# A change to a kernel

A Trainium2 kernel in raw Bass. Each change is traced through the code before it is run; then its result is given, and at the end why.

## The inputs

From the reference program:

~~~python
kernel_name = 'mk_recurrent_d2_jaxref_r8_9a9610'
~~~

The reference program's inputs, by name, type and shape:

~~~text
L0_attn_x: float32 [8, 512, 128]
L0_attn_W_dq: float32 [64, 128]
L0_attn_W_uq: float32 [128, 64]
L0_attn_W_dkv: float32 [64, 128]
L0_attn_W_uk: float32 [128, 64]
L0_attn_W_uv: float32 [128, 64]
L0_attn_W_o: float32 [128, 128]
L0_ffn_w1: float32 [8, 128, 64]
L0_ffn_b1: float32 [8, 64]
L0_ffn_w2: float32 [8, 64, 128]
L0_ffn_b2: float32 [8, 128]
L0_ffn_centroids: float32 [8, 128]
L0_ffn_w_route: float32 [8, 128]
L1_attn_Wk: float32 [64, 128]
L1_attn_bk: float32 [64]
L1_attn_Wv: float32 [128, 128]
L1_attn_bv: float32 [128]
L1_attn_Wq: float32 [64, 128]
L1_attn_bq: float32 [64]
L1_attn_gamma: float32 [128]
L1_attn_beta: float32 [128]
L1_ffn_weight: float32 [128, 128]
~~~

## The kernel

This version passes the check below. Parts that the changes do not touch are left out, as marked.

~~~python
from contextlib import ExitStack
import concourse.bass as bass
from concourse import mybir
ALU = mybir.AluOpType
ACT = mybir.ActivationFunctionType
F32 = mybir.dt.float32
BF16 = mybir.dt.bfloat16
AX_X = mybir.AxisListType.X
P = 128
HEADS, HD = 16, 8
EXPERTS, HID = 8, 64
DS = 64
VK = 128 + DS
LR = 0.01
LN_EPS = 1e-5
NORM_EPS = 1e-12
NEG = -1e30
PARTS = 3
QUAD = 32
STACK_DMAS, WRITE_DMAS = 6, 6
# ... lines 21 to 26 stand in the diff
UNITS = 10
ONES = 1 + 0x3F80 / 2 ** 23
LEVELS = 7
SQ = 32
IN_SQUARE = 4
A_PIECES = ("xnt", "q", "k", "logits", "gt", "m_rows0", "h0", "h1", "h2", "h3", "v", "gb0", "gb1", "gb2", "gb3", "m_rows1", "out")
C0_PIECES = ("c_xn2t", "c_kt", "c_vk", "c_gram", "lev_a1", "lev_a2", "lev_a3", "lev_a4", "lev_a5", "lev_a6",
             "lev_d1", "lev_d2", "lev_d3", "lev_d4", "lev_d5", "c_u0", "c_u1", "c_u2", "c_u3", "c_r1", "c_r2", "c_r3", "c_y0", "c_y1", "c_y2")
# ... lines 35 to 71 left out
PLAN_SECOND = ("load_x", "ln1_stats", "ln1_rstd", "ln1_norm", "xnt", "q", "k", "stacks0", "stacks1")
PLAN_NEXT = ("rn", "logits", "gates", "gate_norm", "gt", "h0", "h1", "h2", "h3", "gelu", "v", "m_parts0", "m_rows0", "m_parts1")
PLAN_OLDER = ("c_u3", "c_y3", "c_out")
PLAN_CURRENT = ("gb0", "gb1", "gb2", "gb3", "out", "pv0", "pv1", "pv2", "yt", "x1", "m_rows1", "zero_state")
SEQUENCES = 8
class SecondLayer:
    TILES3, TILES2 = 10, 5
    def __init__(self, tiles3, tiles2, vk, squares, small, banks):
# ... lines 80 to 83 left out
        self.diag, self.inv_sq, self.invT_sq, self.a_sq = (squares4[:, n, :].rearrange("p (i c) -> p i c", c=SQ) for n in range(4))
# ... lines 85 to 91 left out
class Seq:
    def __init__(self, c):
        self.c, self.parity = c, c % 2
    def count(self, per, k):
        return self.c * per + k
def head_of(grp, hh):
    return FH * (grp // FILLS) + FILLS * hh + grp % FILLS
def iteration(second, nxt, cur, prev, older, plan=PLAN):
    for step in range(1 + max(at[0] for at in plan)):
        for u in range(UNITS):
            if step < GROUPS:
                yield "unit", (cur, nxt, step, u)
            for name in plan.get((step, u), []):
# ... lines 105 to 110 left out
                of = second if name in PLAN_SECOND else nxt if name in PLAN_NEXT else \
                    cur if name in PLAN_CURRENT or name.startswith("last:") else older if name in PLAN_OLDER else prev
                name = name.removeprefix("last:").removeprefix("prev:")
                if of is not None:
                    yield name, (of, step) if name in ("pv0", "pv1") else (of, step - 1) if name in ("pv2", "yt") else (of,)
# ... lines 116 to 125 left out
def numbers(pieces, last_apart=False):
    table, count = {}, [0, 0]
    for piece, at in schedule():
        if piece in pieces:
            own = int(last_apart and at[0].c == SEQUENCES - 1)
            table[at[0].c, piece] = count[own]
            count[own] += 1
# ... lines 133 to 135 left out
def after(eng, sem, value):
    if value > 0:
        eng.wait_ge(sem, value)
def two_layers(nc, x_in, W_dq, W_uq, W_dkv, W_uk, W_uv, W_o, w1_in, b1_in, w2_in, b2_in, cent_in, route_in,
               Wk_in, bk_in, Wv_in, bv_in, Wq_in, bq_in, gamma_in, beta_in, sign_in, out):
    SEQS, TOK, D = x_in.shape
    NT = TOK // P
# ... lines 143 to 146 left out
    with ExitStack() as ctx:
        def sb(name, shape, dt=F32):
            return ctx.enter_context(nc.sbuf_tensor(name, shape, dt))
# ... lines 150 to 153 left out
        ps_s = psum("ps_s", [P, 2, 512])
        ps_e = psum("ps_e", [P, 2, 512])
# ... lines 156 to 160 left out
        identb = sb("identb", [P, P], BF16)
        negmask = sb("negmask", [P, P], BF16)
        eye_sq = sb("eye_sq", [P, SQ])
        low_sq = sb("low_sq", [P, SQ])
        up_sq = sb("up_sq", [P, IN_SQUARE, SQ])
        strict = sb("strict", [P, P])
        pick = sb("pick", [MAXROW, NC, P], BF16)
# ... lines 168 to 173 stand in the diff
        uqT = sb("uqT", [QL, P])
        oT = sb("oT", [P, P])
        wqeT = sb("wqeT", [P, P])
        keffT = sb("keffT", [KVL, P])
        veff = sb("veff", [KVL, P])
        w_q = sb("w_q", [P, P])
        w_k = sb("w_k", [P, P])
# ... lines 181 to 192 left out
        b2p = sb("b2p", [MAXROW, PARTS, P], BF16)
# ... lines 194 to 204 left out
        qst = [sb(f"qst{p}", [P, HEADS, TOK], BF16) for p in range(2)]
        kst = [sb(f"kst{p}", [P, HEADS, TOK], BF16) for p in range(2)]
        vaug = sb("vaug", [P, NT, HEADS, 32])
# ... lines 208 to 212 left out
        xnT = [sb(f"xnT{p}", [P, TOK]) for p in range(2)]
# ... lines 214 to 216 left out
        parts = [sb(n, [P, PARTS, TOK], BF16) for n in ("qparts", "kparts")]
        rest = [xn[:, :, :].rearrange("p i d -> p (i d)"), sb("krest", [P, TOK])[:, :]]
# ... lines 219 to 229 left out
        gparts = sb("gparts", [P, NT, PARTS, QUAD], BF16)
        gT = sb("gT", [MAXROW, TOK], BF16)
        hid = sb("hid", [P, NC, TOK])
        tG = sb("tG", [P, TOK])
        cand = sb("cand", [P, NT, HEADS, 3])
        nm = sb("nm", [P, NT, HALF_HEADS])
        nmrest = sb("nmrest", [P, NT, HALF_HEADS])
        mparts = sb("mparts", [P, NT, PARTS, 32], BF16)
        mrow = sb("mrow", [PARTS * 32, TOK], BF16)
        prob = sb("prob", [P, UNITS, 512])
        yT = sb("yT", [P, TOK])
# ... lines 241 to 245 left out
        body = SecondLayer([tile3(sb(f"second{n}", [P, TOK])[:, :]) for n in range(SecondLayer.TILES3)],
                           [sb(f"second_flat{n}", [P, TOK])[:, :] for n in range(SecondLayer.TILES2)],
                           sb("vk", [P, NT, VK])[:, :, :], [sb(n, [P, P])[:, :] for n in ("rhs", "u_sb", "state")], small,
                           (ps_c0[:, :], ps_c1[:, :]))
        done = [t[:, 2 * n:2 * n + 2, :].bitcast(F32) for t in (qst[0], kst[0]) for n in range(HEADS // 2)]
        small = [[None, sb(f"last_{n}", shape)] for n, shape in (
            ("stats", [P, NT, 6]), ("mv", [P, NT, 2]), ("vare", [P, 2, NT]), ("rstd", [P, 2, NT]))]
        last = SecondLayer([t.rearrange("p a (x d) -> p (a x) d", d=P) for t in done[:SecondLayer.TILES3]],
                           [t.rearrange("p a c -> p (a c)") for t in done[SecondLayer.TILES3:SecondLayer.TILES3 + SecondLayer.TILES2]],
                           parts[0][:, :, :].rearrange("p r q -> p (r q)").bitcast(F32).rearrange("p (i d) -> p i d", i=NT),
                           [rest[1][:, P * n:P * n + P] for n in range(3)], small, (ps_s[:, 0, :], ps_s[:, 1, :]))
# ... lines 257 to 263 stand in the diff
        s_filled s_emptied e_filled e_emptied
        stats0 stats1 mv0 mv1 var0 var1 rstd0 rstd1 norm0 norm1 norm2
        ss_ready ssm_ready rn_ready hi_ready mid_ready parts_ready
        cos_ready top_ready keep_ready dlt_ready ex_ready gm_ready gsum_ready grec_ready gate_ready
        ghi_ready grest_ready gmid_ready gparts_ready gelu_ready tg_ready
        nm_ready mhi_ready mrest_ready mmid_ready mparts_ready
        rden_ready attg_ready x1_ready y3_filled early_ready sy_ready
        diag_ready dtmp_ready inv1_ready invt_ready pair_ready blocks_ready turned_ready tf_ready syg_ready out_ready""".split()
        S = {n: sem(n) for n in names}
        second_names = """c0_filled c0_emptied c1_filled c1_emptied stats1 mv1 var1 rstd1 norm1 norm2
        diag_ready dtmp_ready inv1_ready invt_ready pair_ready blocks_ready turned_ready tf_ready syg_ready out_ready stored""".split()
        body.S = S
        last.S = {n: sem("last_" + n) for n in second_names}
# ... lines 277 to 281 left out
        def half(t, lv, a):
            return t[:, :, :].rearrange("p i (n a w) -> p i n a w", a=2, w=1 << lv)[:, :, :, a, :]
        def half_bank(bank, lv, a):
            return bank[:, :].rearrange("p (i n a w) -> p i n a w", i=NT, a=2, w=1 << lv)[:, :, :, a, :]
        def bcast(ap, axis, n):
            ap = ap.unsqueeze(axis)
            shape = list(ap.shape)
            shape[axis] = n
            return ap.to_broadcast(shape)
        def run(pieces):
            for name, at in schedule():
                if name in pieces:
                    pieces[name](*at)
# ... lines 295 to 300 left out
        loads = [
            (w2s[:, :, :], w2_in.rearrange("(c a) f d -> (a f) c d", a=2))] + [
            (b2f[QUAD * r:QUAD * r + PARTS * EXPERTS, :], bcast(b2_in, 0, PARTS)) for r in range(PARTS)] + [
# ... lines 304 to 313 left out
        def _(sp):
            sp.dma_start(xn[:, :, :], x_view[0]).then_inc(S["x_loaded"], 16)
            for dst, src in q_loads:
                sp.dma_start(dst, src).then_inc(S["q_loaded"], 16)
            for dst, src in k_loads:
                sp.dma_start(dst, src).then_inc(S["k_loaded"], 16)
            sp.dma_start(att[:, :, :], x_view[1]).then_inc(S["second_loaded"], 16)
            sp.dma_start(w1s[:, :, :], w1_in.rearrange("e d f -> d e f")).then_inc(S["expert_loaded"], 16)
            sp.wait_ge(S["small_zeroed"], 1)
            for dst, src in zero_loads + loads:
                sp.dma_start(dst, src).then_inc(S["loaded"], 16)
            def dram(view, b):
                return view[b.c]
            def load_residual(b):
                after(sp, S["x1_ready"], b.count(1, 0))
                sp.dma_start(x_res[:, :, :], dram(x_view, b)).then_inc(S["res_loaded"], 16)
            def load_x(b):
                sp.wait_ge(S["parts_ready"], b.count(2, -1))
                sp.dma_start(xn[:, :, :], dram(x_view, b)).then_inc(S["x_loaded"], 16)
            def write_parts(b, n):
                after(sp, S[f"stack_loaded1_{b.parity}"], 16 * STACK_DMAS * (b.c // 2))
                if b.c == 0 and n == 0:
                    return
                tensors = (0, 1) if b.c == 0 else (n,)
                for r, ready in enumerate(("hi_ready", "mid_ready", "parts_ready")):
                    for t in tensors:
                        sp.wait_ge(S[ready], b.count(2, t + 1))
                        to = (q_scratch[b.parity][:, r], k_scratch[b.parity][r])[t]
                        sp.dma_start(to.rearrange("d h q -> h d q"), parts[t][:, r, :]).then_inc(S["scratch_written"], 16)
            def load_stacks(b, half):
                heads = slice(HALF_HEADS * half, HALF_HEADS * (half + 1))
                span = slice(HALF_HEADS * TOK * half, HALF_HEADS * TOK * (half + 1))
                loaded = S[f"stack_loaded{half}_{b.parity}"]
                after(sp, S["e_filled"], b.count(GROUPS * UNITS, GROUPS * UNITS * (half - 3) // 2))
                sp.wait_ge(S["scratch_written"], 16 * b.count(WRITE_DMAS, WRITE_DMAS))
# ... lines 349 to 360 stand in the diff
                sp.dma_start(max_scratch, mrow[:, :]).then_inc(S["mscratch_written"], 16)
                sp.wait_ge(S["mscratch_written"], b.count(32, 16 * half + 16))
# ... lines 363 to 368 stand in the diff
                sp.wait_ge(S["ones_ready"], 1)
                for p in range(2):
                    sp.dma_start(kst[p][PAIRS:SROWS, :, :], bcast(ones_bf[:, :], 1, HEADS)).then_inc(S["ones_loaded"], 16)
            def c_out(b):
                r, o = second_layer(b)
                if b.c == SEQS - 1:
                    return store_last(b, slice(NT - 1, NT), 2)
                sp.wait_ge(r.S["out_ready"], o.count(1, 1))
                sp.dma_start(dram(out_view, b), r.out_sb[:, :, :]).then_inc(r.S["stored"], 16)
            def store_last(b, tiles, n):
                sp.wait_ge(last.S["out_ready"], n)
                sp.dma_start(dram(out_view, b)[:, tiles, :], last.out_sb[:, tiles, :]).then_inc(last.S["stored"], 16)
            run({"gb0": load_residual, "load_x": load_x, "q": lambda b: write_parts(b, 0), "k": lambda b: write_parts(b, 1),
                     "stacks0": lambda b: load_stacks(b, 0), "stacks1": lambda b: load_stacks(b, 1),
                     "m_rows0": lambda b: m_rows(b, 0), "m_rows1": lambda b: m_rows(b, 1), "late_loads": load_late, "c_out": c_out,
                     "early_out": lambda b: store_last(b, slice(0, NT - 1), 1)})
            sp.wait_ge(body.S["stored"], 16 * (SEQS - 1))
            sp.wait_ge(last.S["stored"], 32)
        @block.gpsimd
        def _(pool):
            g = nc.gpsimd
            steps = [0]
            def chain(ins):
                steps[0] += 1
                ins.then_inc(S["mask_step"], 1)
                pool.wait_ge(S["mask_step"], steps[0])
# ... lines 395 to 397 left out
            g.tensor_copy(identb[:, :], ident[:, :]).then_inc(S["const_ready"], 1)
# ... lines 399 to 401 left out
            g.memset(halfpow[:, :, :], -0.5).then_inc(S["small_zeroed"], 1)
            chain(g.memset(body.state, 0.0))
            chain(g.memset(ones_row[:, :], 1.0))
            g.memset(ones_bf[:, :], 1.0).then_inc(S["ones_ready"], 1)
            def constants():
                chain(g.memset(negmask[:, :], 0.0))
                chain(g.affine_select(out=negmask[:, :], in_=negmask[:, :], compare_op=ALU.is_ge, fill=NEG, base=0,
                                      pattern=[[-1, P]], channel_multiplier=1))
                for n, t in enumerate((wkT[:, 0:DS], wqT[:, 0:DS])):
                    g.memset(t, 0.0).then_inc(S["const_ready"], 1)
                    pool.wait_ge(S["const_ready"], n + 2)
# ... lines 413 to 415 left out
                g.memset(gT[:, :], 0.0).then_inc(S["const_ready"], 1)
# ... lines 417 to 420 left out
            def masks():
                chain(g.memset(vaug[:, :, :, :], 0.0))
                for odd in range(FILLS):
                    chain(g.memset(vaug[:, :, odd:HEADS:FILLS, FW * odd + HD:FW * odd + HD + 1], 1.0))
                chain(g.memset(pick[:, :, :], 0.0))
                for r in range(PARTS):
                    chain(g.affine_select(out=pick[:, :, :].rearrange("p c (a f) -> p c a f", a=2),
                                          in_=pick[:, :, :].rearrange("p c (a f) -> p c a f", a=2),
                                          compare_op=ALU.not_equal, fill=1.0, base=-EXPERTS * r,
# ... lines 430 to 435 stand in the diff
                full = body.hn
                low = full[:, 0, :].rearrange("p (n a) -> p n a", a=2)[:, :, 0]
                chain(g.memset(full[:, :, :], 0.0))
                chain(g.memset(low, 1.0))
                chain(g.affine_select(out=low, in_=low, compare_op=ALU.is_equal, fill=0.0, base=-1,
                                      pattern=[[-2, P // 2]], channel_multiplier=1))
                for n in range(P // SQ):
                    sq = slice(SQ * n, SQ * n + SQ)
# ... lines 444 to 455 left out
                for n in range(P // SQ):
                    sq = slice(SQ * n, SQ * n + SQ)
# ... lines 458 to 487 left out
            def token_norms(b):
# ... lines 489 to 491 left out
                after(pool, S["norm1"], NT * (b.c - 1))
                after(pool, S["cos_ready"], b.count(1, 0))
                g.tensor_tensor(rn[:, :], ssm[:, :], halfpow[:, 0, :], ALU.pow).then_inc(S["rn_ready"], 1)
            def gates(b):
                pool.wait_ge(S["gate_ready"], b.count(1, 1))
                def rows(n):
                    return gparts[:, :, :, EXPERTS * n:EXPERTS * (n + 1)]
                g.tensor_copy(rows(0), bcast(gate[:, :, :], 2, PARTS)).then_inc(S["ghi_ready"], 1)
# ... lines 500 to 502 left out
                g.tensor_copy(rows(1), bcast(grest[:, :, :], 2, PARTS)).then_inc(S["gmid_ready"], 1)
                pool.wait_ge(S["gmid_ready"], b.count(1, 1))
                g.tensor_tensor(rows(2), bcast(grest[:, :, :], 2, PARTS), rows(1), ALU.subtract).then_inc(S["gparts_ready"], 1)
            def m_parts(b, half):
                H = HALF_HEADS
                pool.wait_ge(S["nm_ready"], b.count(2, half + 1))
                if half:
# ... lines 510 to 513 left out
                pool.wait_ge(S["mhi_ready"], b.count(2, half + 1))
                g.tensor_tensor(nmrest[:, :, :], nm[:, :, :], mparts[:, :, 0, 0:H], ALU.subtract).then_inc(S["mrest_ready"], 1)
                pool.wait_ge(S["mrest_ready"], b.count(2, half + 1))
                g.tensor_copy(mparts[:, :, 1, 0:H], nmrest[:, :, :]).then_inc(S["mmid_ready"], 1)
                pool.wait_ge(S["mmid_ready"], b.count(2, half + 1))
# ... lines 519 to 529 left out
            def c_gram(b):
                r, o = second_layer(b)
                pool.wait_ge(r.S["diag_ready"], o.count(P // SQ, P // SQ))
                g.tensor_tensor(r.a_sq, r.diag, bcast(low_sq[:, :], 1, NT), ALU.mult).then_inc(r.S["dtmp_ready"], 1)
                pool.wait_ge(r.S["dtmp_ready"], o.count(1, 1))
                g.tensor_tensor(r.inv_sq, bcast(eye_sq[:, :], 1, NT), r.a_sq, ALU.subtract).then_inc(r.S["inv1_ready"], 1)
                g.tensor_tensor(r.pair_up[:, 0, :, :], r.diag, bcast(up_sq[:, 0, :], 1, NT), ALU.mult).then_inc(r.S["pair_ready"], 1)
# ... lines 537 to 539 left out
            def c_out(b):
# ... lines 541 to 550 left out
                g.tensor_tensor(r.out_sb[:, :, :], x1[b.parity][:, :, :], r.syg[:, :, :], ALU.add).then_inc(r.S["out_ready"], 1)
            def c_ffn(b):
# ... lines 553 to 559 left out
                g.tensor_tensor(last.out_sb[:, :, :], x1[b.parity][:, :, :], last.syg[:, :, :], ALU.add).then_inc(S["early_ready"], 1)
# ... lines 561 to 571 left out
        def _(pe):
            mm, tr = nc.tensor.matmul, nc.tensor.transpose
            pe.wait_ge(S["const_ready"], 1)
            done = [0]
            def prep(ins):
                done[0] += 1
                ins.then_inc(S["prep_pe"], 1)
            def ready(n):
                pe.wait_ge(S["prep_out"], n)
            def before_maxima():
                pe.wait_ge(S["const_ready"], 4)
                keep_busy(8)
            def keep_busy(n):
                for _ in range(n):
                    mm(ps_e[:, 1, :].rearrange("p (a c) -> p a c", c=P), identb[:, :], bcast(identb[:, :], 1, 4), start=True, stop=True,
                       skip_group_check=True)
# ... lines 588 to 603 left out
            def prepare():
                pe.wait_ge(S["loaded"], LOADED)
# ... lines 606 to 609 left out
                pe.wait_ge(S["expert_loaded"], 16)
# ... lines 611 to 624 left out
            def settle():
                pe.wait_ge(S["masks_ready"], 2)
                pe.wait_ge(S["ones_loaded"], 32)
# ... lines 628 to 636 left out
            def tok(i):
                return slice(i * P, (i + 1) * P)
            def xnt(b):
                a_fill(b, "xnt")
                pe.wait_ge(S["norm0"], b.count(NT, NT))
                for i in range(NT):
                    last = tr(ps_a[:, tok(i)], x_tile(b)[:, i, :], ident[:, :])
# ... lines 644 to 646 left out
            def qk(b, n):
                bank = ps_a
                if b.c == 0 and n == 1:
                    bank = ps_v
# ... lines 651 to 653 left out
                mm(bank[:, :], (w_q, w_k)[n][:, :], xnT[b.parity][:, :], start=True, stop=True).then_inc(S["a_filled"], 1)
                if b.c == 0 and n == 1:
                    keep_busy(3)
            def v(b):
# ... lines 658 to 660 left out
                for i in range(NT):
                    last = mm(ps_a[:, tok(i)], xnT[b.parity][:, tok(i)], w_v[:, :], start=True, stop=True)
                last.then_inc(S["a_filled"], 1)
            def logits(b):
# ... lines 665 to 667 left out
                for i in range(NT):
                    last = mm(ps_a[:, 16 * i:16 * i + 16], xnT[b.parity][:, tok(i)], rwT[:, :], start=True, stop=True)
                last.then_inc(S["a_filled"], 1)
            def gt(b):
                a_fill(b, "gt")
                pe.wait_ge(S["gparts_ready"], b.count(1, 1))
                for i in range(NT):
                    last = tr(ps_a[:, :].bitcast(BF16)[0:MAXROW, tok(i)],
                              gparts[:, i, :, :].rearrange("p r e -> p (r e)"), identb[:, :])
                last.then_inc(S["a_filled"], 1)
            def h(b, c):
                a_fill(b, f"h{c}")
                mm(ps_a[:, :], w1s[:, 2 * c:2 * c + 2, :].rearrange("p e f -> p (e f)"), xnT[b.parity][:, :], start=True, stop=True)\
# ... lines 681 to 683 left out
            def gb(b, c):
                a_fill(b, f"gb{c}")
                mm(ps_a[:, :], pick[:, c, :], gT[:, :], start=True, stop=True).then_inc(S["a_filled"], 1)
            def out_piece(b):
                a_fill(b, "out")
                pe.wait_ge(S["b2_ready"], PARTS)
                for i in range(NT):
                    for c in range(NC):
                        mm(ps_a[:, tok(i)], hid[:, c, tok(i)], w2s[:, c, :], start=(i == 0 and c == 0), stop=False,
                           skip_group_check=True)
                    last = mm(ps_a[:, tok(i)], gT[:, tok(i)], b2s[:, :], start=False, stop=True, skip_group_check=True)
                last.then_inc(S["a_filled"], 1)
            def m_rows(b, half):
                a_fill(b, f"m_rows{half}")
                pe.wait_ge(S["mparts_ready"], b.count(2, half + 1))
                for i in range(NT):
                    last = tr(ps_a[:, :].bitcast(BF16)[0:PARTS * 32, tok(i)],
                              mparts[:, i, :, :].rearrange("p r h -> p (r h)"), identb[:, :])
                last.then_inc(S["a_filled"], 1)
            def unit(cur, nxt, grp, u):
                if nxt is not None:
                    s_unit(nxt, grp, u)
                if cur is not None:
                    e_unit(cur, grp, u)
                else:
                    keep_busy(1)
            def e_unit(b, grp, u):
                q, k = qst[b.parity], kst[b.parity]
                bank = u % 2
                after(pe, S["e_emptied"], b.count(GROUPS * UNITS, UNITS * grp + u - 1))
                if grp % 2 == 0 and u == 0:
# ... lines 715 to 730 stand in the diff
                bank = u % 2
                after(pe, S["s_emptied"], b.count(GROUPS * UNITS, UNITS * grp + u - 1))
# ... lines 733 to 745 stand in the diff
                if piece == 0:
                    after(pe, S["v_emptied"], b.count(2 * FILLS, 2 * (grp // FILLS)))
                    if grp == 0:
                        pe.wait_ge(S["v_ready"], b.count(1, 1))
                        pe.wait_ge(S["a_emptied"], A_NUMBER[b.c, "v"] + 1)
                pe.wait_ge(S["e_emptied"], b.count(GROUPS * UNITS, UNITS * grp + (4, 8, 10)[piece]))
                for j, u0, at in (((0, 0, 0),), ((1, 4, 0), (3, 4, 384)), ((2, 8, 0),))[piece]:
                    for hh in range(GH):
                        u, o = (u0 + hh, at) if j != 2 else (u0 + hh // 2, 256 * (hh % 2))
                        last = mm(ps_v[32 * hh:32 * hh + 32, P * j:TOK], vaug[:, j, head_of(grp, hh), :],
                                  prob[:, u, o:o + TOK - P * j], start=(j == 0 and grp % FILLS == 0),
                                  stop=(j == 2 and grp % FILLS == FILLS - 1), skip_group_check=True)
                last.then_inc(S["pv_used"], 1)
            def yt(b, grp):
                if grp % FILLS < FILLS - 1:
                    return
                pe.wait_ge(S["v_emptied"], b.count(2 * FILLS, 2 * (grp // FILLS) + 1))
                for i in range(NT):
                    last = tr(ps_v[:, tok(i)], yT[:, tok(i)], ident[:, :])
                last.then_inc(S["yt_filled"], 1)
            def c_xn2t(b):
# ... lines 767 to 769 left out
                for i in range(NT):
                    last = tr(r.ps_c0[:, tok(i)], r.xn2[:, i, :], ident[:, :])
                last.then_inc(r.S["c0_filled"], 1)
            def c_ht(b):
# ... lines 774 to 776 left out
                for i in range(NT):
                    last = tr(r.ps_c1[:, tok(i)], r.hn[:, i, :], ident[:, :])
                last.then_inc(r.S["c1_filled"], 1)
            def c_kt(b):
# ... lines 781 to 783 left out
                mm(r.ps_c0[:, :], wkT[:, :], r.hT[:, :], start=True, stop=True).then_inc(r.S["c0_filled"], 1)
            def c_qt(b):
                r, o = second_layer(b)
                c1_fill(b, "c_qt")
                mm(r.ps_c1[:, :], wqT[:, :], r.hT[:, :], start=True, stop=True).then_inc(r.S["c1_filled"], 1)
            def c_vk(b):
                r, o = second_layer(b)
                for bank, fill, filled, n in ((r.ps_c0, c0_fill, "c0_filled", "c_vk"), (r.ps_c1, c1_fill, "c1_filled", "c_vk")):
                    fill(b, n)
                    for m in range(2):
                        i = m if bank is r.ps_c0 else 2 + m
                        last = mm(bank[:, VK * m:VK * (m + 1)], r.hT[:, tok(i)], wvk[:, :], start=True, stop=True)
                    last.then_inc(r.S[filled], 1)
            def c_gram(b):
                r, o = second_layer(b)
                c0_fill(b, "c_gram")
                for i in range(NT):
                    last = mm(r.ps_c0[:, tok(i)], r.kT[:, tok(i)], r.kT[:, tok(i)], start=True, stop=True)
                last.then_inc(r.S["c0_filled"], 1)
                c1_fill(b, "c_gram")
                for i in range(NT):
                    last = mm(r.ps_c1[:, tok(i)], r.kT[:, tok(i)], r.qT[:, tok(i)], start=True, stop=True)
                last.then_inc(r.S["c1_filled"], 1)
            def squares(bank, lhsT, rhs, at):
                for i in range(NT):
                    for row, col in at:
                        last = mm(bank[SQ * col:SQ * col + SQ, SQ * i:SQ * i + SQ], lhsT(row, col, i), rhs[SQ * row:SQ * row + SQ, i, :],
                                  start=True, stop=True, skip_group_check=True)
# ... lines 812 to 815 left out
            H = 2 * SQ
            def lev_a(b, lv):
# ... lines 818 to 827 left out
                else:
                    pe.wait_ge(r.S["blocks_ready"], blocks_moved(b))
                    pe.wait_ge(r.S["turned_ready"], o.count(P // SQ, P // SQ))
                    for i in range(NT):
                        last = mm(r.ps_c0[H:P, H * i:H * i + H], r.gram[0:H, i, H:P], r.inv_lo[0:H, i, :], start=True, stop=True,
                                  skip_group_check=True)
# ... lines 834 to 837 left out
            def lev_d(b, lv):
# ... lines 839 to 851 left out
                else:
                    for i in range(NT):
                        last = mm(r.ps_c1[0:H, H * i:H * i + H], r.a_hi[H:P, i, :], r.invT[H:P, i, H:P], start=True, stop=True,
                                  skip_group_check=True)
# ... lines 856 to 868 left out
            def c_r(b, c):
                r, o = second_layer(b)
                c0_fill(b, f"c_r{c}")
                mm(r.ps_c0[:, 0:P], r.kT[:, tok(c)], r.state[:, :], start=True, stop=True).then_inc(r.S["c0_filled"], 1)
# ... lines 873 to 882 left out
            def c_y(b, c):
# ... lines 884 to 887 left out
                if c < NT - 1:
                    mm(r.ps_c0[:, 0:P], r.vk[:, c, VK - P:VK], r.u_sb[:, :], start=True, stop=True).then_inc(r.S["c0_filled"], 1)
# ... lines 890 to 911 left out
        def _(act):
# ... lines 913 to 917 left out
            def prep(n, dst, src, scale=None):
                act.wait_ge(S["prep_pe"], n)
                (copy(dst, src) if scale is None else nc.scalar.mul(dst, src, scale)).then_inc(S["prep_out"], 1)
# ... lines 921 to 929 left out
            def prepare():
                act.wait_ge(S["loaded"], LOADED)
                act.wait_ge(S["route_loaded"], 16)
                act.wait_ge(S["cent_rn_ready"], 1)
                nc.scalar.mul(rw[0:EXPERTS, :], nat["cent"][:, :], cent_rn[:, 1:2]).then_inc(S["prep_out"], 1)
                prep(6, vecT[:, :], ps_c0[:, 0:NC + 4])
                act.wait_ge(S["prep_out"], 7)
                nc.scalar.mul(bq_lr[:, :], vecT[:, NC + 3:NC + 4], LR).then_inc(S["prep_out"], 1)
                prep(7, rwT[:, :], ps_c1[:, 0:2 * EXPERTS])
            def prepare2():
                act.wait_ge(S["const_ready"], 4)
# ... lines 941 to 944 left out
                af(sgT[:, :], ps_c1[:, P:2 * P], ACT.Sign).then_inc(S["prep_sign"], 1)
                act.wait_ge(S["prep_sign"], 1)
                nc.scalar.mul(sgT[:, :], sgT[:, :], 0.5).then_inc(S["prep_out"], 1)
# ... lines 948 to 961 left out
            def xnt(b):
                a_full(b, "xnt")
                copy(xnT[b.parity][:, :], ps_a[:, :]).then_inc(S["a_emptied"], 1)
# ... lines 965 to 972 left out
            def v(b):
# ... lines 974 to 978 left out
                copy(vaug[:, :, 0:HEADS:FILLS, 0:HD], by_turn[:, :, :, 0, :]).then_inc(S["v_ready"], 1)
                copy(vaug[:, :, 1:HEADS:FILLS, FW:FW + HD], by_turn[:, :, :, 1, :]).then_inc(S["a_emptied"], 1)
# ... lines 981 to 983 left out
            def gt(b):
                a_full(b, "gt")
                copy(gT[:, :], ps_a[:, :].bitcast(BF16)[0:MAXROW, 0:TOK]).then_inc(S["a_emptied"], 1)
# ... lines 987 to 996 left out
            def m_rows(b, half):
                a_full(b, f"m_rows{half}")
                after(act, S["mscratch_written"], b.count(32, 16 * half))
                copy(mrow[:, :], ps_a[:, :].bitcast(BF16)[0:PARTS * 32, 0:TOK]).then_inc(S["a_emptied"], 1)
            def unit(cur, nxt, grp, u):
                if cur is None:
                    return
                act.wait_ge(S["e_filled"], cur.count(GROUPS * UNITS, UNITS * grp + u + 1))
                if u in (0, 4, 8):
                    after(act, S["pv_used"], cur.count(3 * GROUPS, 3 * (grp - 1) + u // 4 + 1))
                af(prob[:, u, :], ps_e[:, u % 2, :], ACT.Exp).then_inc(S["e_emptied"], 1)
            def pv(b, grp):
                if grp != FILLS - 1:
                    return
                act.wait_ge(S["pv_used"], b.count(3 * GROUPS, 3 * grp + 3))
# ... lines 1012 to 1028 left out
            def c_gram(b):
                r, o = second_layer(b)
                c0_full(b, "c_gram")
                for n in range(P // SQ):
                    sq = slice(SQ * n, SQ * n + SQ)
                    nc.scalar.mul(r.diag[sq, :, :], r.ps_c0[sq, :].rearrange("p (i d) -> p i d", i=NT)[:, :, sq], LR).then_inc(r.S["diag_ready"], 1)
# ... lines 1035 to 1070 left out
        def _(dve):
            vec = nc.vector
            def prepare():
                dve.wait_ge(S["loaded"], LOADED)
                vec.tensor_scalar(w2s[:, :, :], w2s[:, :, :], 0.5, None, ALU.mult).then_inc(S["prep_out2"], 1)
                vec.tensor_scalar(b2r[:, 0, :], b2f[:, :], 0.5, None, ALU.mult).then_inc(S["prep_out2"], 1)
                dve.wait_ge(S["prep_out2"], 2)
                vec.tensor_copy(b2p[:, 0, :], b2r[:, 0, :]).then_inc(S["prep_out2"], 1)
                dve.wait_ge(S["prep_out2"], 3)
                vec.tensor_tensor(b2r[:, 1, :], b2r[:, 0, :], b2p[:, 0, :], ALU.subtract).then_inc(S["prep_out2"], 1)
                dve.wait_ge(S["prep_out2"], 4)
                vec.tensor_copy(b2p[:, 1, :], b2r[:, 1, :]).then_inc(S["prep_out2"], 1)
                dve.wait_ge(S["prep_out2"], 5)
                vec.tensor_tensor(b2p[:, 2, :], b2r[:, 1, :], b2p[:, 1, :], ALU.subtract).then_inc(S["prep_out2"], 1)
                dve.wait_ge(S["prep_out2"], 6)
                for r in range(PARTS):
                    vec.tensor_copy(b2s[QUAD * r:QUAD * (r + 1), :], b2p[QUAD * r:QUAD * (r + 1), r, :]).then_inc(S["b2_ready"], 1)
            def before_maxima():
                dve.wait_ge(S["const_ready"], 4)
            def settle():
                dve.wait_ge(S["masks_ready"], 2)
                dve.wait_ge(S["prep_out"], PREP_OUT)
# ... lines 1093 to 1127 left out
            def split_rest(b, n):
                dve.wait_ge(S["hi_ready"], b.count(2, n + 1))
                after(dve, S["parts_ready"], b.count(2, 0))
                bank = ps_v if b.c == 0 and n == 1 else ps_a
                vec.tensor_tensor(rest[n], bank[:, :], parts[n][:, 0, :], ALU.subtract).then_inc(S["a_emptied"], 1)
# ... lines 1133 to 1137 left out
            def logits(b):
# ... lines 1139 to 1141 left out
                vec.tensor_tensor(coss[:, :, :], lg[:, :, 0:EXPERTS], bcast(rn[:, :], 2, EXPERTS), ALU.mult).then_inc(S["cos_ready"], 1)
# ... lines 1143 to 1153 left out
            def gate_norm(b):
# ... lines 1155 to 1162 left out
                vec.tensor_tensor(gate[:, :, :], gm[:, :, :], bcast(grec[:, :], 2, EXPERTS), ALU.mult).then_inc(S["gate_ready"], 1)
# ... lines 1164 to 1172 left out
            def unit(cur, nxt, mgrp, u):
                if nxt is None:
                    return
                i, keys, hds = S_UNIT[u]
# ... lines 1177 to 1183 left out
            def m_parts(b, half):
                dve.wait_ge(S["s_emptied"], b.count(GROUPS * UNITS, GROUPS * UNITS * (half + 1) // 2))
# ... lines 1186 to 1188 left out
            def pv(b, grp):
                if grp == GROUPS - 1:
                    dve.wait_ge(S["pv_used"], b.count(3 * GROUPS, 3 * grp + 3))
                    vec.tensor_copy(yT[:, :], ps_v[:, :]).then_inc(S["v_emptied"], 1)
            def yt(b, grp):
# ... lines 1194 to 1204 left out
                vec.tensor_tensor(att[:, :, w * fill:w * (fill + 1)].rearrange("p i (h d) -> p i h d", h=FH), y[:, :, :, 0:HD],
                                  bcast(rden[:, :, :], 3, HD), ALU.mult).then_inc(S["v_emptied"], 1)
# ... lines 1207 to 1225 left out
            def lev_d(b, lv):
                r, o = second_layer(b)
                H = P // 2
                def bank(t, rows, width):
                    return t[rows, 0:NT * width].rearrange("p (i c) -> p i c", c=width)
                if lv <= IN_SQUARE:
                    c0_full(b, f"lev_d{lv}")
                    vec.tensor_tensor(r.inv_sq, r.inv_sq, bank(r.ps_c0, slice(0, P), SQ), ALU.subtract).then_inc(r.S["c0_emptied"], 1)
                    dve.wait_ge(r.S["c0_emptied"], C0_NUMBER[b.c, f"lev_d{lv}"] + 1)
                    squares_turned(r)
                elif lv == IN_SQUARE + 1:
                    c0_full(b, f"lev_d{lv}")
                    rows = slice(SQ, 2 * SQ)
                    vec.tensor_scalar(r.inv_lo[rows, :, 0:SQ], bank(r.ps_c0, rows, SQ), -1.0, None, ALU.mult).then_inc(r.S["c0_emptied"], 1)
                    c1_full(b, f"lev_d{lv}")
                    rows = slice(0, SQ)
                    vec.tensor_scalar(r.invT[rows, :, SQ:2 * SQ], bank(r.ps_c1, rows, SQ), -1.0, None, ALU.mult).then_inc(r.S["invt_ready"], 1)
                    rows = slice(H, H + SQ)
                    vec.tensor_scalar(r.invT[rows, :, H + SQ:P], bank(r.ps_c1, rows, SQ), -1.0, None, ALU.mult).then_inc(r.S["c1_emptied"], 1)
                else:
                    c1_full(b, f"lev_d{lv}")
                    vec.tensor_scalar(r.invT[0:H, :, H:P], bank(r.ps_c1, slice(0, H), H), -1.0, None, ALU.mult).then_inc(r.S["c1_emptied"], 1)
# ... lines 1248 to 1263 left out
            def x1_piece(b):
# ... lines 1265 to 1271 left out
                vec.tensor_tensor(x1[b.parity][:, :, :], x_res[:, :, :], att[:, :, :], ALU.add).then_inc(S["x1_ready"], 1)
# ... lines 1273 to 1312 left out
S_UNIT = [(i, (P * i, P * i + P), (0, 1, 2, 3)) for i in range(4)] + [
# ... lines 1314 to 1337 left out
~~~

## The check

Each version is built for the chip and then run in the instruction-level simulator with its race detector on. The run must end, and the outputs must be finite and agree with the reference within bounds. A version can fail by a data race, a semaphore race, a deadlock, NaN or inf, wrong values, a read of memory that it has not written, or a refusal by the build. The simulator fills memory that was never written with NaN and refuses most reads of bytes that still belong to an earlier tile.

## Change 1, to the kernel above

~~~diff
--- before.py
+++ after.py
@@ -21,6 +21,9 @@
 PAIRS = PARTS * PARTS * HD
 MAXROW = 96
 SROWS = PAIRS + PARTS
+MROWS = 128 - SROWS
+EVEN = 48
+FIRST_WIDE = 2
 HALF_HEADS = 8
 GROUPS, GH = 4, 4
 FILLS, FH, FW = 2, 8, 16
@@ -168,6 +171,7 @@
         halfpow = sb("halfpow", [P, 2, 4])
         ones_row = sb("ones_row", [1, P])
         ones_bf = sb("ones_bf", [PARTS, TOK], BF16)
+        zeros_bf = sb("zeros_bf", [PARTS, TOK], BF16)
         nat = {n: sb("nat_" + n, s) for n, s in (
             ("dq", [QL, P]), ("uq", [P, QL]), ("dkv", [KVL, P]), ("uk", [P, KVL]), ("uv", [P, KVL]), ("o", [P, P]),
             ("wk", [DS, P]), ("wv", [P, P]), ("wq", [DS, P]), ("sg", [P, P]), ("cent", [EXPERTS, P]))}
@@ -257,7 +261,7 @@
         max_scratch = nc.dram_tensor("max_scratch", (PARTS * 32, TOK), BF16).ap()
         q_scratch = nc.dram_tensor("q_scratch", (2, HD, PARTS, HEADS, TOK), BF16).ap()
         k_scratch = nc.dram_tensor("k_scratch", (2, PARTS, HD, HEADS, TOK), BF16).ap()
-        names = """expert_loaded const_ready mask_step loaded ones_ready ones_loaded prep_pe prep_out prep_out2 prep_sign small_zeroed b2_ready
+        names = """expert_loaded pads_loaded0 pads_loaded1 zeros_ready zeros_loaded const_ready mask_step loaded ones_ready ones_loaded prep_pe prep_out prep_out2 prep_sign small_zeroed b2_ready
         q_loaded k_loaded cent_loaded route_loaded second_loaded late_loaded cent_ss_ready cent_rn_ready masks_ready
         x_loaded res_loaded scratch_written stack_loaded0_0 stack_loaded1_0 stack_loaded0_1 stack_loaded1_1 mscratch_written mrow_loaded stored
         a_filled a_emptied c0_filled c0_emptied c1_filled c1_emptied pv_used yt_filled v_emptied v_ready
@@ -349,12 +353,21 @@
                 q_rows = q_scratch[b.parity].rearrange("d r h q -> (d r) (h q)")[:, span]
                 k_rows = k_scratch[b.parity].rearrange("s d h q -> (s d) (h q)")[:, span]
                 n3 = PARTS * HD
+                if b.c >= FIRST_WIDE:
+                    sp.wait_ge(S["zeros_ready"], 1)
+                    sp.dma_start(qst[b.parity][PAIRS:SROWS, heads, :], bcast(zeros_bf[:, :], 1, HALF_HEADS)).then_inc(S["zeros_loaded"], 16)
                 for s in range(PARTS):
                     sp.dma_start(qst[b.parity][n3 * s:n3 * s + n3, heads, :].rearrange("p h q -> p (h q)"), q_rows,
                                  max_dma_last_dim=1024).then_inc(loaded, 16)
                 for r in range(PARTS):
                     sp.dma_start(kst[b.parity][r:PAIRS:PARTS, heads, :].rearrange("p h q -> p (h q)"), k_rows,
                                  max_dma_last_dim=1024).then_inc(loaded, 16)
+            def load_pads(p):
+                few = MROWS - EVEN
+                for st, of in ((qst[p], identb), (kst[p], negmask)):
+                    for rows in (slice(few, MROWS), slice(0, few)):
+                        sp.dma_start(st[SROWS + rows.start:SROWS + rows.stop, :, :].rearrange("p h (i c) -> p (h i) c", c=P),
+                                     bcast(of[rows, :], 1, HEADS * NT)).then_inc(S[f"pads_loaded{p}"], 16)
             def m_rows(b, half):
                 sp.wait_ge(S["a_emptied"], A_NUMBER[b.c, f"m_rows{half}"] + 1)
                 after(sp, S["mrow_loaded"], b.count(32, 16 * half))
@@ -363,6 +376,8 @@
                 sp.dma_start(qst[b.parity][PAIRS:SROWS, HALF_HEADS * half:HALF_HEADS * (half + 1), :].rearrange("r h q -> r (h q)"),
                              max_scratch.rearrange("(r h) q -> r h q", r=PARTS)[:, 0:HALF_HEADS, :].rearrange("r h q -> r (h q)"),
                              max_dma_last_dim=4096).then_inc(S["mrow_loaded"], 16)
+                if half and b.c < 2:
+                    load_pads(b.parity)
             def load_late():
                 for dst, src in late_loads:
                     sp.dma_start(dst, src).then_inc(S["late_loaded"], 16)
@@ -430,6 +445,7 @@
                                           pattern=[[-2, NC], [-1, 2], [0, HID]], channel_multiplier=1))
                 pool.sem_inc(S["masks_ready"], 1)
             def masks2():
+                g.memset(zeros_bf[:, :], 0.0).then_inc(S["zeros_ready"], 1)
                 chain(g.memset(strict[:, :], 1.0))
                 chain(g.affine_select(out=strict[:, :], in_=strict[:, :], compare_op=ALU.is_gt, fill=0.0, base=0,
                                       pattern=[[1, P]], channel_multiplier=-1))
@@ -715,16 +731,22 @@
                     pe.wait_ge(S["mrow_loaded"], b.count(32, 8 * grp + 16))
                 todo = [(u, 0, 0)] if u < 4 else [(u - 4, 1, 0), (u - 4, 3, 384)] if u < 8 else \
                     [(2 * (u - 8), 2, 0), (2 * (u - 8) + 1, 2, 256)]
+                masked = MROWS if b.c >= FIRST_WIDE else 0
                 if u < 4:
-                    diag = ps_e[:, bank, 0:P].rearrange("p (a c) -> p a c", a=1)
+                    diag = ps_e[:, bank, masked:P].rearrange("p (a c) -> p a c", a=1)
                 else:
                     step = 384 if u < 8 else 256
-                    diag = ps_e[:, bank, :].rearrange("p (a c) -> p a c", c=P)[:, 0:step // P + 1:step // P, :]
-                mm(diag, negmask[:, :], bcast(identb[:, :], 1, len(todo)), start=True, stop=False, skip_group_check=True)
+                    diag = ps_e[:, bank, :].rearrange("p (a c) -> p a c", c=P)[:, 0:step // P + 1:step // P, masked:P]
+                mm(diag, negmask[:, :], bcast(identb[:, masked:P], 1, len(todo)), start=True, stop=False, skip_group_check=True)
                 for hh, j, at in todo:
                     hd = head_of(grp, hh)
-                    last = mm(ps_e[:, bank, at:at + TOK - P * j], k[0:SROWS, hd, tok(j)], q[0:SROWS, hd, P * j:TOK],
-                              start=False, stop=True, skip_group_check=True)
+                    if masked:
+                        last = mm(ps_e[:, bank, at:at + P], k[:, hd, tok(j)], q[:, hd, tok(j)],
+                                  start=False, stop=True, skip_group_check=True)
+                    own = P if masked else 0
+                    if P * j + own < TOK:
+                        last = mm(ps_e[:, bank, at + own:at + TOK - P * j], k[0:SROWS, hd, tok(j)], q[0:SROWS, hd, P * j + own:TOK],
+                                  start=False, stop=True, skip_group_check=True)
                 last.then_inc(S["e_filled"], 1)
             def s_unit(b, grp, u):
                 q, k = qst[b.parity], kst[b.parity]
@@ -733,13 +755,20 @@
                 if grp % 2 == 0 and u == 0:
                     pe.wait_ge(S[f"stack_loaded{grp // 2}_{b.parity}"], 16 * STACK_DMAS * (b.c // 2 + 1))
                 i, keys, hds = S_UNIT[u]
+                wide = b.c >= FIRST_WIDE
+                if wide and grp % 2 == 0 and u == 0:
+                    pe.wait_ge(S["zeros_loaded"], 16 * (2 * (b.c - FIRST_WIDE) + grp // 2 + 1))
+                if b.c in (FIRST_WIDE, FIRST_WIDE + 1) and grp == 0 and u == 0:
+                    pe.wait_ge(S[f"pads_loaded{b.parity}"], 64)
+                rows, masked = (P, MROWS) if wide and u < NT else (PAIRS, 0)
                 for n, hh in enumerate(hds):
                     w = keys[1] - keys[0]
                     hd = head_of(grp, hh)
-                    last = mm(ps_s[:, bank, w * n:w * (n + 1)], q[0:PAIRS, hd, tok(i)], k[0:PAIRS, hd, keys[0]:keys[1]],
+                    last = mm(ps_s[:, bank, w * n:w * (n + 1)], q[0:rows, hd, tok(i)], k[0:rows, hd, keys[0]:keys[1]],
                               start=(n == 0), stop=True, skip_group_check=True)
                 if u < NT:
-                    last = mm(ps_s[:, bank, :].rearrange("p (a c) -> p a c", a=GH), identb[:, :], bcast(negmask[:, :], 1, GH),
+                    last = mm(ps_s[:, bank, :].rearrange("p (a c) -> p a c", a=GH)[:, :, masked:P], identb[:, :],
+                              bcast(negmask[:, masked:P], 1, GH),
                               start=False, stop=True, skip_group_check=True)
                 last.then_inc(S["s_filled"], 1)
             def pv(b, grp, piece):
~~~

### Trace

1. The diff, hunk by hunk.
 - Constants: MROWS = 128 - 75 = 53, EVEN = 48, FIRST_WIDE = 2.
 - New SBUF `zeros_bf` [3, TOK] BF16.
 - Five new semaphores: `pads_loaded0`, `pads_loaded1`, `zeros_ready`, `zeros_loaded`; the fifth name does not exist, see step 2.
 - `load_stacks`: for b.c >= 2, a DMA of zeros into `qst[parity][72:75, heads]`, on `zeros_loaded`.
 - `load_pads`: four DMAs into rows 75:128 of `qst[p]` and `kst[p]`.
 - SP `m_rows`: calls `load_pads` after half 1 of sequences 0 and 1.
 - Pool `masks2`: memset of `zeros_bf`.
 - `e_unit`: narrower mask matmul, diagonal block with 128 rows, remainder with 75, bank `ps_e[:, u % 2]`.
 - `s_unit`: new waits, 128 rows for u < 4, narrower mask matmul, bank `ps_s`.

2. Correction of the count: the new names are four, `pads_loaded0 pads_loaded1 zeros_ready zeros_loaded`. The Trainium skill's overview gives 256 semaphores per core, of which some are reserved, and the printed name lists stay near half of 256. `zeros_bf` adds 1 KiB per partition, and the total cannot be formed from the printed lines.

3. Pad geometry. `few = 5`. Slice (5, 53) writes st[80:128] from of[5:53], 48 rows; slice (0, 5) writes st[75:80] from of[0:5]. The destination viewed as (h i) c is 64 runs of 128, and `bcast(of[rows, :], 1, 64)` matches. Both sides are BF16, so no cast is asked of the SP queue. The largest DMA has 48 x 64 = 3072 short runs over 16 engines, far below 65,535 each. Legal.

4. Mask values in `s_unit`. `negmask[p, c]` is NEG where c > p. Row 75+r of q is 1 at column r of each block; row 75+r of k is negmask[r, :]. Their product gives negmask[query, key] for queries 0..52 and 0 otherwise. The identity matmul now covers key columns 53..127 only. A query of 53 or more can be masked only at a key of 54 or more, so it is covered. A query below 53 with a key of 53 or more gets -2e30, finite. Rows 72:75 give zeros times ones, provided that the zero DMA has landed.

5. Mask values in `e_unit`. The output is [key, query]. The mask matmul covers queries 53..127; the extra rows cover queries 0..52. The diag view is [p, 1 or 2, 75] and the moving operand `bcast(identb[:, 53:P], 1, len(todo))` agrees.

6. Do the `has_written` bits still work with the narrower start? The first matmul clears the whole bank and sets columns 53..127 of its blocks. The 128-wide matmul then overwrites columns 0..52 and adds on the rest. For j = 0 the remainder writes 128:512 from q 128:512. For j = 1 it writes 128:384 from q 256:512. For j = 3, 384 + 128 is not below 512, so only the block runs, at 384:512. For j = 2 at 256 the remainder is 384:512 from q 384:512. All remainder columns have clear bits and are overwritten. In `s_unit` the start on n = 0 still covers the bank and the mask comes last. Closed by the PSUM rules of the Trainium skill.

7. Who writes the pad rows before their first read? Sequence 2 waits `pads_loaded0` >= 64 at grp 0, u 0; sequence 3 waits `pads_loaded1` >= 64. Each is 4 x 16, the full total, and later sequences follow on the same PE queue. `load_pads` is issued after `m_rows(b, 1)` of sequence 0 or 1, one iteration before s(2) or s(3). Its sources are final: the maxima behind that `a_emptied` passed PE's `const_ready` >= 4, after the negmask chain. Sequences 0 and 1 read only rows up to 75, so nothing meets the pad writes.

8. Is the zero write ordered with the reads of rows 72:75 by e(c-2)? For half 0, 40*(-3)//2 = -60, so the wait is 40c - 60 = 40(c-2) + 20: groups 0 and 1 of c-2, heads 0..7. For half 1 it is 40(c-1), all of c-2. Those e-units had waited `mrow_loaded`, so the earlier maxima write had landed. Closed.

9. Can `m_rows(c, half)` overwrite zeros while s(c) still reads them? Half 0 touches heads 0..7, which are groups 0 and 1 by `head_of`. DVE `m_parts` waits `s_emptied` at 40c + 20, and the maxima pass through Pool, PE and ACT before SP sees `a_emptied`. Closed. The `zeros_bf` memset precedes SP's `zeros_ready` wait, and the next Pool instruction touches other bytes.

10. The count on `zeros_loaded`. PE waits `16 * (2 * (b.c - FIRST_WIDE) + grp // 2 + 1)`: 16 for (2, grp 0), 32 for (2, grp 2), 48 and 64 for sequence 3, 176 and 192 for sequence 7. The totals agree with two DMAs per sequence, so no deadlock follows from a number.

11. May two zero DMAs be in flight when PE waits for the first? Take c = 2. Half 0 is issued once `e_filled` >= 20, half 1 once `e_filled` >= 40. Both need only e(0), whose last unit stands in the iteration before s(2, 0, 0), since `unit` pairs e of cur with s of nxt and `m_rows0` of nxt becomes `m_rows1` of cur. SP waits on `e_filled` and `scratch_written` between them, never on `zeros_loaded`. No other printed engine waits on it before s(2, 0, 0). So half 1 can be incrementing when PE waits for 16.

12. Does queue order save this? The Trainium skill's DMA page says completion is not FIFO per issuing engine, and that two DMAs in flight on one semaphore can fill each other's count; it asks for one semaphore per slot in flight. A three-partition transfer uses few engines, and the issuing sequencer posts the remainder of the 16 at once. Half 1's immediate increments can therefore complete a count of 16 while half 0 is still landing.

13. Could the stack wait just before it order the zeros? `stack_loaded0_0` >= 96 counts the six DMAs issued after the zero DMA, and not the zero DMA's own increments on `zeros_loaded`. By `e_filled` alone the same overlap could exist between half 1 of c and half 0 of c+1: the latter needs e_filled 40c - 20, reached at e(c-1, 1, 9), while PE's wait for half 1 stands only at s(c, 2, 0), later in the queue.

14. Contrast with neighbours. `stack_loaded` is split by half and parity, and each is waited on at its full outstanding total. `mrow_loaded` is shared by halves, but SP has `after(sp, S["mrow_loaded"], b.count(32, 16 * half))` before the next increment. `pads_loaded` is waited at its total. Of these only `zeros_loaded` is waited on part-way with a later increment possibly outstanding.

15. Weighing. Mask algebra, bank bits, pad contents and write order all close. The remaining fault is the shared `zeros_loaded`: the wait for 16 at s(2, 0, 0) can be met by increments of the half 1 DMA. The wait itself is the first thing not ordered. In ordinary timing half 0 lands long before half 1 is issued, so values would probably be right, and the forecast rests on the race detector judging order and not timing. The forecast is a semaphore race.

Verdict before the run: it fails with a semaphore race (chance of passing: 35 in 100).

### Result

The version failed with a semaphore race.

~~~text
SemaphoreRace: PE (I-2008) waits for semaphore $104 zeros_loaded >= 16, which can be met by SP (I-170) (incremented it to 16) and also by SP (I-180) (incremented it to 32): on hardware the wait may pass after either.
~~~

## Trying a fix

Steps 11 to 13 found it: PE (I-2008) is the wait of sequence 2 for `zeros_loaded` >= 16, SP (I-170) the half 0 zero DMA, SP (I-180) the half 1 one. Each half needs its own semaphore.

~~~diff
--- before.py
+++ after.py
@@ -262,5 +262,5 @@
         q_scratch = nc.dram_tensor("q_scratch", (2, HD, PARTS, HEADS, TOK), BF16).ap()
         k_scratch = nc.dram_tensor("k_scratch", (2, PARTS, HD, HEADS, TOK), BF16).ap()
-        names = """expert_loaded pads_loaded0 pads_loaded1 zeros_ready zeros_loaded const_ready mask_step loaded ones_ready ones_loaded prep_pe prep_out prep_out2 prep_sign small_zeroed b2_ready
+        names = """expert_loaded pads_loaded0 pads_loaded1 zeros_ready zeros_loaded0 zeros_loaded1 const_ready mask_step loaded ones_ready ones_loaded prep_pe prep_out prep_out2 prep_sign small_zeroed b2_ready
         q_loaded k_loaded cent_loaded route_loaded second_loaded late_loaded cent_ss_ready cent_rn_ready masks_ready
         x_loaded res_loaded scratch_written stack_loaded0_0 stack_loaded1_0 stack_loaded0_1 stack_loaded1_1 mscratch_written mrow_loaded stored
@@ -356,5 +356,5 @@
                 if b.c >= FIRST_WIDE:
                     sp.wait_ge(S["zeros_ready"], 1)
-                    sp.dma_start(qst[b.parity][PAIRS:SROWS, heads, :], bcast(zeros_bf[:, :], 1, HALF_HEADS)).then_inc(S["zeros_loaded"], 16)
+                    sp.dma_start(qst[b.parity][PAIRS:SROWS, heads, :], bcast(zeros_bf[:, :], 1, HALF_HEADS)).then_inc(S[f"zeros_loaded{half}"], 16)
                 for s in range(PARTS):
                     sp.dma_start(qst[b.parity][n3 * s:n3 * s + n3, heads, :].rearrange("p h q -> p (h q)"), q_rows,
@@ -758,5 +758,5 @@
                 wide = b.c >= FIRST_WIDE
                 if wide and grp % 2 == 0 and u == 0:
-                    pe.wait_ge(S["zeros_loaded"], 16 * (2 * (b.c - FIRST_WIDE) + grp // 2 + 1))
+                    pe.wait_ge(S[f"zeros_loaded{grp // 2}"], 16 * (b.c - FIRST_WIDE + 1))
                 if b.c in (FIRST_WIDE, FIRST_WIDE + 1) and grp == 0 and u == 0:
                     pe.wait_ge(S[f"pads_loaded{b.parity}"], 64)
~~~

Each semaphore now rises by 16 per sequence. Half 0 of c+1 needs `e_filled` >= 40c - 20 and half 1 needs 40c; PE reaches both counts only after its waits at s(c, 0, 0) and s(c, 2, 0). Every uncounted increment thus follows the wait. The totals reach 96 each, equal to the last wait. One more semaphore is needed. A second fault hidden in the left-out lines is the main risk, and it looks small. Chance of passing: 86 in 100.

The patched version passed the check.

The run confirms the split: no race was reported and values passed, though the patched version was not run on a chip. It cures the fault and gives up no printed overlap, only one more semaphore. "Each half needs its own semaphore" is too strong: an SP wait on `zeros_loaded` for all earlier increments before each next zero DMA, as `mrow_loaded` has, would also order them. Which DMAs I-170 and I-180 are is inferred.

## Why change 1 failed

The rule that decides the case is that, among DMA increments of one semaphore, an increment which a wait did not count must be ordered after the wait or after the increments that it counted. The Trainium skill's DMA page gives the mechanism: DMAs complete independently, and two in flight on one semaphore can fill each other's count.

Before the change `s_unit` read only `q[0:PAIRS]`, so it needed no wait for rows 72:75.

The trace in hindsight. The forecast was right. Step 11 decided it, with step 12 for the mechanism. Step 1's "Five new semaphores" is false; the diff adds four, as step 2 corrected. The `e_filled` and `zeros_loaded` counts of steps 8, 10 and 13 recompute correctly: 40c - 60, 176 and 192, 40c - 20. Step 13's "`stack_loaded0_0` >= 96" is false for sequence 2: the wait there is 16 * 6 * (2 // 2 + 1) = 192, and 96 is sequence 0's. Its point stands, since 192 still does not count the zero DMA's own increments on `zeros_loaded`. The result settles the doubt for the wait at 16. Steps 7, 11 and 13, and the try's claim that PE reaches both counts only after its waits, rely on a schedule whose plan lines are partly left out, and step 15's remark that "values would probably be right" is a guess. The patched version passed, so the check found no second fault behind the first.

To carry over. When a change adds DMAs on a new semaphore, check for each partial wait whether the next DMA on that semaphore can be issued before the wait has passed. If it can, and its issue is not ordered after the increments that the wait counts either, add one of these orders, wait for the full outstanding total, or split the semaphore, here by half.
